# A change to a kernel

A Trainium2 kernel in raw Bass. Each change is traced through the code before it is run; then its result is given, and at the end why.

## The inputs

The reference program's inputs, by name, type and shape:

~~~text
L0_attn_x: float32 [2, 1024, 128]
L0_attn_time_decay: float32 [128]
L0_attn_time_first: float32 [128]
L0_attn_w_tk: float32 [128, 128]
L0_attn_w_tv: float32 [128, 128]
L0_attn_w_tr: float32 [128, 128]
L0_attn_w_ck: float32 [128, 512]
L0_attn_w_cv: float32 [512, 128]
L0_attn_w_cr: float32 [128, 128]
L0_attn_ln1_g: float32 [128]
L0_attn_ln1_b: float32 [128]
L0_attn_ln2_g: float32 [128]
L0_attn_ln2_b: float32 [128]
L0_attn_mix_k: float32 [1, 1, 128]
L0_attn_mix_v: float32 [1, 1, 128]
L0_attn_mix_r: float32 [1, 1, 128]
L0_attn_cmix_k: float32 [1, 1, 128]
L0_attn_cmix_r: float32 [1, 1, 128]
L0_ffn_gw1: float32 [32, 128]
L0_ffn_gb1: float32 [32]
L0_ffn_gw2: float32 [8, 32]
L0_ffn_gb2: float32 [8]
L0_ffn_qWm: float32 [128, 128]
L0_ffn_qU: float32 [8, 128, 16]
L0_ffn_qS: float32 [8, 16]
L0_ffn_qV: float32 [8, 16, 128]
L0_ffn_qb: float32 [128]
L0_ffn_kWm: float32 [128, 128]
L0_ffn_kU: float32 [8, 128, 16]
L0_ffn_kS: float32 [8, 16]
L0_ffn_kV: float32 [8, 16, 128]
L0_ffn_kb: float32 [128]
L0_ffn_vWm: float32 [128, 128]
L0_ffn_vU: float32 [8, 128, 16]
L0_ffn_vS: float32 [8, 16]
L0_ffn_vV: float32 [8, 16, 128]
L0_ffn_vb: float32 [128]
L0_ffn_oWm: float32 [128, 128]
L0_ffn_oU: float32 [8, 128, 16]
L0_ffn_oS: float32 [8, 16]
L0_ffn_oV: float32 [8, 16, 128]
L0_ffn_ob: float32 [128]
~~~

## The kernel

This version passes the check below. Parts that the changes do not touch are left out, as marked.

~~~python
import concourse.bass as bass
from concourse import mybir
from contextlib import ExitStack
B, T, C = 2, 1024, 128
P = 128
TILES = B * T // P
CHUNK = 512
CHUNKS = B * T // CHUNK
HEADS, HD = 16, 8
EXPERTS, RANK, GATE_H = 8, 16, 32
PAIRS = B * HEADS // 2
KEY_TILES = T // P
PARTS = 3
HALF = 64
# ... lines 15 to 21 left out
PV_BANK, A_BANK = 4, 5
# ... lines 23 to 25 left out
FILL_JOBS = {2: [("turn", 0), ("turn", 1)], 5: [("turn", 2), ("turn", 3)], 9: [("values", 0)], 12: [("values", 1)]}
FILL_JOBS.update({15 + 2 * m: [("mixed", m)] for m in range(6)})
FILL_JOBS.update({26: [("late", 0)], 28: [("late", 1)], 30: [("late", 2)], 31: [("late", 3)]})
FILL_JOBS.update({38: [("mixed", 6)], 40: [("mixed", 7)], 42: [("mixed", 8)]})
LATE_JOBS = {2: ("mixed", 9), 3: ("mixed", 10), 9: ("mixed", 11), 10: ("values", 2), 15: ("values", 3)}
# ... lines 31 to 36 stand in the diff
STEPS = PAIRS * KEY_TILES
PRODUCT_STEP = {"mean": 26, "var": 28, "cr": 35, "ck0": 36, "ck1": 37, "ck2": 38, "ck3": 39, "cv": 42}
FAR = 3.0e38
EPS = 1e-5
NEG_INF = -1e38
SCALE = float(HD) ** -0.5
# ... lines 43 to 47 left out
def build(nc, x, cols, mats, rows, gw1, gb1, gw2, gb2, out):
# ... lines 49 to 51 left out
    with ctx:
        def sb(name, shape, dt=F32):
            return ctx.enter_context(nc.sbuf_tensor(name, shape, dt))
        def sem(name):
            return ctx.enter_context(nc.semaphore(name))
# ... lines 57 to 63 left out
        x_sb = sb("x_sb", [P, TILES, C])
# ... lines 65 to 70 left out
        RT = sb("RT", [P, B, T])
        ident = sb("ident", [P, P])
# ... lines 73 to 82 left out
        sums = sb("sums", [P, CHUNKS])
# ... lines 84 to 95 left out
        w_eff = sb("w_eff", [P, 4, B, P])
        work = sb("work", [P, 2, CHUNKS, CHUNK])
        parts = sb("parts", [P, 2, PARTS, CHUNKS, CHUNK], BF16)
        ctx_T, den_T = (parts[:, t, 0:2, :, :].rearrange("p i n t -> p (i n t)").bitcast(F32).rearrange(
            "p (n t) -> p n t", t=CHUNK) for t in range(2))
        V = sb("V", [P, PAIRS, KEY_TILES, 2 * HD])
        q_main = sb("q_main", [P, SETS, T], BF16)
        k_main = sb("k_main", [P, SETS, T], BF16)
        q_tail = sb("q_tail", [P, 2, T], BF16)
        k_tail = sb("k_tail", [P, 2, T], BF16)
        quarter_in = sb("quarter_in", [P, CHUNKS, CHUNK])
        v_op = sb("v_op", [P, 2, KEY_TILES, 2, 32])
        probs = sb("probs", [P, 4, 2, CHUNK])
# ... lines 109 to 114 stand in the diff
        banks = ctx.enter_context(nc.psum_tensor("banks", [P, 8, CHUNK], F32))
        def col(name):
            i = COLS.index(name)
            return col_sb[:, i:i + 1]
        def mat(name):
            return mat_sb[:, MATS.index(name), :]
# ... lines 121 to 123 left out
        gated = sem("gated")
# ... lines 125 to 130 left out
        late_split = sem("late_split")
        h2_carried = sem("h2_carried")
        ctx_copied = sem("ctx_copied")
# ... lines 134 to 136 left out
        v_ready = sem("v_ready")
        v_set = sem("v_set")
        b_ready = sem("b_ready")
        pv_done = sem("pv_done")
        final_ready = sem("final_ready")
        out_done = sem("out_done")
# ... lines 143 to 146 left out
        zeros_ok = sem("zeros_ok")
        eps_ok = sem("eps_ok")
        run_set = sem("run_set")
        rt_ready = sem("rt_ready")
# ... lines 151 to 154 left out
        xob_ready = sem("xob_ready")
# ... lines 156 to 158 left out
        mixed = sem("mixed")
        carried = sem("carried")
        windows = sem("windows")
# ... lines 162 to 181 left out
        kvr_read = sem("kvr_read")
# ... lines 183 to 202 left out
        den_step = sem("den_step")
# ... lines 204 to 209 left out
        weff_ready = sem("weff_ready")
        v_ps = sem("v_ps")
        mean2_ps = sem("mean2_ps")
        cv_ps = sem("cv_ps")
        a_ready = sem("a_ready")
        half_combined = sem("half_combined")
# ... lines 216 to 221 stand in the diff
        rows_ps = sem("rows_ps")
        q_rows_kept = sem("q_rows_kept")
        k_rows_kept = sem("k_rows_kept")
# ... lines 225 to 238 left out
        v_read = sem("v_read")
# ... lines 240 to 242 left out
        main_in = [[sem(f"main_in{s}{e}") for e in range(2)] for s in range(SETS)]
# ... lines 244 to 246 left out
        ctx_out = [sem(f"ctx_out{s}") for s in range(2)]
        attn_in = [sem(f"attn_in{n}") for n in range(CHUNKS)]
# ... lines 249 to 252 left out
        of_hT = hT[:, :, :].rearrange("p b t -> p (b t)")
        (w2, ln_s, den, ecr) = (xn_spare[:, n, :].rearrange("p (b t) -> p b t", b=B) for n in range(CHUNKS))
        (d1, d2, d3, w1) = (work[:, 1, n, :].rearrange("p (b t) -> p b t", b=B) for n in range(CHUNKS))
# ... lines 256 to 261 stand in the diff
        of_u = u_s[:, :, :, :].rearrange("p i b o -> p (i b o)")
        of_mats = mat_sb[:, 0:8, :].rearrange("p m c -> p (m c)")
        late = [of_u[:, 0:CHUNK], of_u[:, CHUNK:], of_mats[:, 0:CHUNK], of_mats[:, CHUNK:]]
        row_of = quarter_in[0:2 * HD, 0, 0:PARTS * P].bitcast(BF16).rearrange("r (t i m) -> r t i m", t=2, i=PARTS)
        h_tok = work[:, 0, :, :].rearrange("p n (k c) -> p (n k) c", c=C)
        h_shift = [xn_spare[:, n, :] for n in range(CHUNKS)]
        mix_slot = [work[:, 1, n, :] for n in range(CHUNKS)]
        ctx_out_T = [xnT[:, n // 2, CHUNK * (n % 2):CHUNK * (n % 2 + 1)] for n in range(CHUNKS)]
        mix_slot += [RT[:, n // 2, CHUNK * (n % 2):CHUNK * (n % 2 + 1)] for n in range(CHUNKS)]
        mix_slot += [work[:, 0, n, :] for n in range(CHUNKS)]
        run = sb("run", [P, 4, B, QT + 1])
        run_max, run_sum, run_acc, h2 = (run[:, i, :, :] for i in range(4))
        def bank(i):
            return banks[:, i, :]
        def columns_of(t, n):
            return t[:, n // 2, CHUNK * (n % 2):CHUNK * (n % 2 + 1)]
        def token_tiles(t):
            return t.rearrange("c (p k) -> c k p", k=CHUNK // P)
# ... lines 280 to 283 left out
        def fill_bank(name):
            return (4 + fill_order.index(name)) % 5
# ... lines 286 to 291 left out
        def flat(t):
            return t[:, :, :].rearrange("p b t -> p (b t)")
        def place_of(u):
# ... lines 295 to 301 stand in the diff
            groups = []
            for half in range(2):
                ahead, unit = divmod(LEAD_UNITS + 2 * (step % KEY_TILES) + half, UNITS)
                n = step // KEY_TILES + 1 + ahead
                at = len(ring)
                if n < PAIRS:
                    ring += [("place", n, 2 * unit), ("place", n, 2 * unit + 1)]
                groups.append(range(at, len(ring)))
            at = len(ring)
            ring += [("job", name, q) for name, q in jobs_at(step)]
            step_ring.append((*groups, range(at, len(ring))))
        def ring_bank(at):
            return bank(A_BANK + at % 3)
        def filled(at):
            return sum(kind == "place" for kind, _, _ in ring[:at + 1])
        def released(at):
            kind, name, q = ring[at]
# ... lines 319 to 325 stand in the diff
        def program(one_step):
            for p in range(PAIRS):
                for step in range(KEY_TILES):
# ... lines 329 to 331 left out
        def _(sp):
            def head_parts(p, e, t):
                head, b = (2 * p + e) % HEADS, 2 * p // HEADS
                return parts[HD * head:HD * head + HD, t, :, 2 * b:2 * b + 2, :].rearrange("d i n t -> d i (n t)")
            def load_pair(p, s, heads=(0, 1)):
                for e in heads:
                    for i, used in enumerate(K_PARTS):
                        here = slice(HALF * e + PARTS * HD * i, HALF * e + PARTS * HD * i + used * HD)
                        sp.dma_start(q_main[here, s, :], head_parts(p, e, 0)[:, i:i + 1, :].to_broadcast([HD, used, T])
                                     ).then_inc(main_in[s][e], 16)
                        sp.dma_start(k_main[here, s, :], head_parts(p, e, 1)[:, 0:used, :]
                                     ).then_inc(main_in[s][e], 16)
            def load_tails(p, s):
                for e in range(2):
                    last = slice(HALF * e, HALF * e + HD)
                    sp.dma_start(q_tail[last, s, :], head_parts(p, e, 0)[:, 2, :]).then_inc(tail_in[s], 16)
                    sp.dma_start(k_tail[last, s, :], head_parts(p, e, 1)[:, 2, :]).then_inc(tail_in[s], 16)
            def place_max(p, s, some=range(PARTS)):
                sp.wait_ge(turn_read, p + 1)
# ... lines 351 to 357 left out
            def store_ctx(p, s):
                sp.wait_ge(ctx_copied, p + 2)
                sp.dma_start(ctx_dram[bass.ds(p, 1), :, :].rearrange("o r t -> (o r) t"), ctx_sb[:, s % 2, :]
                             ).then_inc(ctx_out[s % 2], 16)
            xv = x.rearrange("b (n p k) c -> (b n) p k c", p=P, k=CHUNK // P)
            for n in (0, 2):
                sp.dma_start(x_sb[:, 4 * n:4 * n + 4, :], xv[n]).then_inc(x_in[n], 16)
            sp.wait_ge(x_in[2], 16)
            sp.dma_start(mat_sb[:, 0:MOE, :], mats[:, 0:MOE, :]).then_inc(moe_in, 16)
            sp.dma_start(mat_sb[:, MOE:, :], mats[:, MOE:, :]).then_inc(rest_in, 16)
            sp.wait_ge(cleared, 1)
            sp.wait_ge(keys_set, 1)
            for j in range(CHUNKS):
                sp.wait_ge(part_ready[j], PARTS)
            load_tails(0, 0)
            load_pair(1, 1)
            load_pair(2, 2)
            sp.wait_ge(v_ready, 2)
# ... lines 376 to 384 stand in the diff
                    if p + 3 == PAIRS // 2:
                        sp.wait_ge(late_split, CHUNKS)
                    sp.wait_ge(b_ready, p * 16 + 1)
                    load_pair(p + 3, (p + 3) % SETS, heads=(0,))
                if p + 1 < PAIRS:
                    if p + 1 == PAIRS // 2:
                        sp.wait_ge(v_ready, CHUNKS)
                    sp.wait_ge(pv_done, p * 8 + 1)
                    stage_v(p + 1, (p + 1) % SETS)
                    load_tails(p + 1, (p + 1) % 2)
# ... lines 395 to 418 stand in the diff
        @block.gpsimd
        def _(pool):
            g = nc.gpsimd
            g.memset(ident[:, :], 0.0).then_inc(consts, 1)
            g.memset(eps_c[:, :], EPS).then_inc(eps_ok, 1)
            pool.wait_ge(consts, 1)
            g.affine_select(out=ident[:, :], in_=ident[:, :], compare_op=ALU.not_equal, fill=1.0, base=0,
# ... lines 426 to 429 left out
            pool.wait_ge(consts, 3)
            g.affine_select(out=lower[:, :, :], in_=lower[:, :, :], compare_op=ALU.is_gt, fill=0.0, base=0,
                            pattern=[[1, EXPERTS], [-1, EXPERTS]], channel_multiplier=0).then_inc(lower_ok, 1)
# ... lines 433 to 438 stand in the diff
            g.memset(run[:, 1, :, QT:QT + 1], 1.0)
            g.memset(run[:, 2:4, :, QT:QT + 1], 0.0).then_inc(run_set, 1)
            for s in range(2):
                g.memset(ctx_sb[:, s, 0:1], 0.0).then_inc(ctx_out[s], 1)
# ... lines 443 to 446 left out
            g.memset(v_op[:, :, :, :, HD:HD + 1], 1.0).then_inc(v_set, 1)
            for b in range(B):
                of_b = slice(TILES // B * b, TILES // B * (b + 1))
# ... lines 450 to 456 left out
            for n in CHUNK_ORDER:
                of_n = slice(4 * n, 4 * n + 4)
                g.tensor_tensor(h_tok[:, of_n, :], xn_tok[:, of_n, :], rstd2[:, of_n].rearrange(
                    "p (k o) -> p k o", o=1).to_broadcast([P, CHUNK // P, C]), ALU.mult).then_inc(h_tok_ready, 1)
# ... lines 461 to 464 left out
            def take_shift(u):
                n = CHUNK_ORDER[u]
                pool.wait_ge(h_ready, max(u + 1, CHUNK_ORDER.index(n - n % 2) + 1))
                g.tensor_tensor(h_shift[n], shifted(n, 0), shifted(n, 1), ALU.subtract).then_inc(h_diff, 1)
            def mix_tokens(u):
                n = CHUNK_ORDER[u]
                for m in range(3 * u, 3 * u + 3):
                    pool.wait_ge(h_scaled, m + 1)
                    g.tensor_tensor(mix_slot[m], mix_slot[m], shifted(n, 1), ALU.add).then_inc(h_mixed, 1)
            def bias_v(n):
                here = V[:, 8 * (n // 2):8 * (n // 2) + 8, 4 * (n % 2):4 * (n % 2) + 4, :]
                pool.wait_ge(v_read, n + 1)
                g.tensor_tensor(here, here, vb_ob[:, 0:1, :].rearrange("p o (r w) -> p r o w", w=2 * HD).to_broadcast(
                    [P, 8, 4, 2 * HD]), ALU.add).then_inc(v_ready, 1)
            def split_late(j):
# ... lines 480 to 488 left out
                g.tensor_tensor(m2, late[j], m1, ALU.subtract).then_inc(late_split, 1)
# ... lines 490 to 504 left out
            def branch(t, q):
                if t == 1:
                    if q == 2:
                        pool.wait_ge(kvr_read, 3 * CHUNKS)
# ... lines 509 to 513 left out
                    g.tensor_tensor(ends[:, :, 0], ends[:, :, QT], zero_c[:, 0:1].to_broadcast([P, 3 * B]),
                                    ALU.add).then_inc(carried, 1)
                    for window, whole in ((k_q, k_of), (gate_q, gate_of), (v_q, v_of), (x_q, xnT[:, :, :])):
                        g.tensor_copy(window[:, :, :], whole[:, :, bass.ds(q * QT, QT)]).then_inc(windows, 1)
                before, after = run_max[:, :, 0:QT], run_max[:, :, 1:]
                if t == 4:
                    pool.wait_ge(run_max_ready, q * 2 + 2)
                    pool.wait_ge(windows, q * 4 + 1)
# ... lines 522 to 525 left out
                if t == 13:
                    pool.wait_ge(exponents, q * 3 + 3)
                    pool.wait_ge(log_sum, q + 1)
                    g.tensor_tensor(d3[:, :, :], d3[:, :, :], ln_s[:, :, :], ALU.add).then_inc(pp_less_k, 1)
# ... lines 530 to 535 left out
                if t == 16:
                    pool.wait_ge(weights_ready, q * 4 + 2)
                    pool.wait_ge(windows, q * 4 + 4)
                    g.tensor_tensor(ev[:, :, :], hi_u[:, :, :], v_q[:, :, :], ALU.mult).then_inc(ev_ready, 1)
                if t == 18:
                    pool.wait_ge(weights_ready, q * 4 + 4)
                    g.tensor_tensor(den[:, :, :], lo_y[:, :, :], hi_y[:, :, :], ALU.add).then_inc(den_ready, 1)
                    g.tensor_tensor(num[:, :, :], hi_y[:, :, :], v_q[:, :, :], ALU.mult).then_inc(y_terms, 1)
                if t == 19:
                    pool.wait_ge(acc_ready, q * 2 + 2)
                    g.tensor_tensor(ev[:, :, :], lo_y[:, :, :], run_acc[:, :, 0:QT], ALU.mult).then_inc(y_terms, 1)
                    pool.wait_ge(y_terms, q * 2 + 2)
                    g.tensor_tensor(num[:, :, :], num[:, :, :], ev[:, :, :], ALU.add).then_inc(num_ready, 1)
                if t == 20:
                    pool.wait_ge(log_den, q + 1)
                    g.tensor_tensor(den[:, :, :], den[:, :, :], gate_q[:, :, :], ALU.add).then_inc(log_both, 1)
                if t == 22:
                    pool.wait_ge(num_ready, q + 1)
                    pool.wait_ge(rec_ready, q + 1)
                    g.tensor_tensor(num[:, :, :], num[:, :, :], rec[:, :, :], ALU.mult).then_inc(ry_ready, 1)
                    pool.wait_ge(ry_ready, q + 1)
                    g.tensor_tensor(x1[:, :, :], num[:, :, :], x_q[:, :, :], ALU.add).then_inc(x1_ready, 1)
# ... lines 558 to 585 left out
                if t == PRODUCT_STEP["cv"] + 1:
# ... lines 587 to 590 left out
                    for b in range(B):
                        last = g.tensor_tensor(there[:, b, :, :], x1[:, b, :].rearrange("c (p k) -> c p k", k=CHUNK // P),
                                               gx[:, b, :].rearrange("c (p k) -> c p k", k=CHUNK // P), ALU.add)
                    last.then_inc(rt_ready, 1)
                    here = x_sb[:, 4 * q:4 * q + 4, :]
# ... lines 596 to 613 left out
            def one_step(p, step):
                now = p * KEY_TILES + step
# ... lines 616 to 625 left out
        def _(act):
# ... lines 627 to 659 left out
            a.activation(gate_h[:, :], banks[0:GATE_H, 4, 0:B], ACT.Relu, bias=gb1_sb[:, 0:1],
                         scale=1.0 / T).then_inc(gate_h_ready, 1)
# ... lines 662 to 698 left out
            def keep_v(n, src):
                act.wait_ge(v_ps, n + 1)
                here = V[:, 8 * (n // 2):8 * (n // 2) + 8, 4 * (n % 2):4 * (n % 2) + 4, :]
                a.copy(here.rearrange("p r k w -> p k r w"), src.rearrange(
                    "p (k r w) -> p k r w", k=CHUNK // P, w=2 * HD)).then_inc(v_read, 1)
            def scale_shift(u):
                act.wait_ge(h_diff, u + 1)
                for m in range(3 * u, 3 * u + 3):
                    a.activation(mix_slot[m], h_shift[CHUNK_ORDER[u]], ACT.Copy,
                                 scale=col("mix_" + "kvr"[m % 3])).then_inc(h_scaled, 1)
            def keep_kvr(m, src):
                n = CHUNK_ORDER[m // 3]
                there, func, scale = ((k_all, ACT.Copy, 1.0), (v_all, ACT.Copy, 1.0), (gate_all, ACT.Exp, -1.0))[m % 3]
                act.wait_ge(kvr_ps, m + 1)
                a.activation(there[n], src, func, scale=scale).then_inc(kvr_read, 1)
            def keep_gate(u):
                n = CHUNK_ORDER[u]
                act.wait_ge(kvr_read, 3 * u + 3)
                a.activation(gate_all[n], gate_all[n], ACT.Ln, bias=1.0).then_inc(gate_ready, 1)
# ... lines 718 to 722 left out
            def copy_turned(p):
# ... lines 724 to 726 left out
                a.copy(max_rows[:, p % 2, :], banks[0:32 * PARTS, PV_BANK, 0:P]).then_inc(turn_read, 1)
# ... lines 728 to 753 left out
            def branch(t, q):
                if t in (5, 6):
                    d, w = ((d1, w1), (d2, w2))[t - 5]
                    act.wait_ge(exponents, q * 3 + t - 4)
                    a.activation(w[:, :, :], d[:, :, :], ACT.Exp, bias=col("decay")).then_inc(decays_ready, 1)
                if t == 12:
                    act.wait_ge(sum_ready, q * 2 + 2)
                    a.activation(ln_s[:, :, :], run_sum[:, :, 0:QT], ACT.Ln).then_inc(log_sum, 1)
                if 14 <= t < 18:
                    weight, sign, bias = weights[t - 14]
                    act.wait_ge(clipped, q * 4 + t - 13)
                    a.activation(weight[:, :, :], weight[:, :, :], ACT.Exp, scale=sign, bias=bias).then_inc(weights_ready, 1)
                if t == 19:
                    act.wait_ge(den_ready, q + 1)
                    a.activation(den[:, :, :], den[:, :, :], ACT.Ln).then_inc(log_den, 1)
                if t == 21:
                    act.wait_ge(log_both, q + 1)
                    a.activation(rec[:, :, :], den[:, :, :], ACT.Exp, scale=-1.0).then_inc(rec_ready, 1)
# ... lines 772 to 775 left out
                if t == PRODUCT_STEP["var"] + 1:
                    act.wait_ge(log_var_q, q + 1)
                    a.activation(rs2[:, :, :], rs2[:, :, :], ACT.Exp, scale=-0.5).then_inc(rs2_ready, 1)
# ... lines 779 to 782 left out
                if t == PRODUCT_STEP["cr"] + 1:
                    act.wait_ge(cr_step, q * 2 + 1)
                    a.activation(ecr[:, :, :], ecr[:, :, :], ACT.Ln, bias=1.0).then_inc(cr_step, 1)
                if t == PRODUCT_STEP["cr"] + 2:
                    act.wait_ge(cr_step, q * 2 + 2)
                    a.activation(ecr[:, :, :], ecr[:, :, :], ACT.Exp, scale=-1.0).then_inc(cr_ready, 1)
# ... lines 789 to 797 left out
            def exps(p, step):
                for h in range(2):
                    act.wait_ge(b_ready, p * 16 + 2 * step + h + 1)
                    a.activation(probs[:, (2 * step + h) % 4, :, :], banks[:, 2 * h:2 * h + 2, :],
                                 ACT.Exp).then_inc(b_read, 1)
            def copy_ctx(p, s, before):
                act.wait_ge(pv_done, (p + 1) * 8)
                act.wait_ge(ctx_out[s % 2], before * 16 + 1)
                a.copy(ctx_sb[:, s % 2, :], bank(PV_BANK)).then_inc(ctx_copied, 1)
            def one_step(p, step):
                now = p * KEY_TILES + step
                exps(p, step)
                if step == 0 and p > 0:
                    copy_ctx(p - 1, p - 1, (p - 1) // 2)
                for t, q in quarters_at(now):
                    branch(t, q)
                if now in LATE_GATES:
                    keep_gate(LATE_GATES[now])
                if now in LATE_JOBS:
                    what, of = LATE_JOBS[now]
                    (keep_kvr if what == "mixed" else keep_v)(of, ring_bank(ring.index(("job", what, of))))
# ... lines 819 to 830 stand in the diff
            v.memset(k_tail[:, :, :], 1.0).then_inc(keys_set, 1)
            def normalise(n):
                for i in range(4 * n, 4 * n + 4):
                    v.tensor_scalar(xn_tok[:, i, :], x_sb[:, i, :], moments[:, i, 0:1], rstd[:, i:i + 1],
                                    ALU.subtract, ALU.mult).then_inc(xn_ready, 1)
            def measure(n):
                dve.wait_ge(x_in[n], 16)
                for i in range(4 * n, 4 * n + 4):
                    v.bn_stats(stats[:, i, :], x_sb[:, i, :]).then_inc(stats_ready, 1)
# ... lines 840 to 875 left out
            v.tensor_scalar(gates_r[:, :, :], gexp[:, :].rearrange("b (e o) -> b e o", o=1).to_broadcast(
                [B, EXPERTS, RANK]), gsum[:, 0:1], None, ALU.mult).then_inc(gates_ready, 1)
# ... lines 878 to 890 left out
            def add_main(i):
                dve.wait_ge(weff_ps, i + 1)
                at, half = WEFF_AT[i]
                v.tensor_tensor(w_eff[:, i, :, :], bank(at)[:, B * P * half:B * P * (half + 1)].rearrange(
                    "p (b o) -> p b o", b=B), mat("qkvo"[i] + "W").rearrange("p (u o) -> p u o", u=1).to_broadcast(
                    [P, B, P]), ALU.add).then_inc(weff_ready, 1)
# ... lines 897 to 917 left out
            v.tensor_copy(k_main[:, 0, 0:CHUNK], bank(2)).then_inc(k_rows_kept, 1)
            dve.wait_ge(rows_ps, 4)
            v.tensor_copy(q_main[:, 0, CHUNK:], bank(1)).then_inc(q_rows_kept, 1)
            def scan(b, out_, c0, data1, op0, op1, done):
                v.tensor_tensor_scan(out_[:, b, 1:], c0[:, b, :], data1, out_[:, b, 0:1], op0, op1).then_inc(done, 1)
            def branch(t, q):
                if t in (2, 3):
                    dve.wait_ge(carried, q + 1)
                    dve.wait_ge(windows, q * 4 + 1)
# ... lines 927 to 930 left out
                if t == 16:
                    dve.wait_ge(ev_ready, q + 1)
                    for b in range(B):
                        scan(b, run_acc, lo_u, ev[:, b, :], ALU.mult, ALU.add, acc_ready)
                if t == PRODUCT_STEP["mean"]:
                    dve.wait_ge(mean2_ps, q + 1)
                    v.tensor_tensor(flat(xc2), flat(x1), ring_bank(ring.index(("job", "mean", q))), ALU.subtract
                                    ).then_inc(centred2, 1)
                if t == PRODUCT_STEP["cv"]:
                    dve.wait_ge(cr_ready, q + 1)
# ... lines 941 to 946 stand in the diff
                u = 16 * e + 2 * c + h
                dve.wait_ge(a_ready, filled(at))
                v.tensor_reduce(half_max[:, n % 2, u:u + 1], ring_bank(at), axis=AX.X, op=ALU.max).then_inc(a_read, 1)
# ... lines 950 to 957 left out
            def one_step(p, step):
                now = p * KEY_TILES + step
                for at in (*step_ring[now][0], *step_ring[now][1]):
# ... lines 961 to 980 stand in the diff
            pe.wait_ge(ident_ok, 1)
            def warm(times):
                for _ in range(times):
                    mm(bank(7)[:, 0:P], neg_ident[:, :], neg_ident[:, :], start=True, stop=True)
            def turn_x(n):
                for k in range(CHUNK // P):
                    last = nc.tensor.transpose(token_tiles(bank(n))[:, k, :], xn_tok[:, 4 * n + k, :], ident[:, :])
                last.then_inc(x_transposed, 1)
# ... lines 989 to 996 left out
            for h in range(CHUNKS // B):
                last = mm(banks[0:GATE_H, 4, 0:B], gw1_sb[:, :], of_b[:, h, :], start=(h == 0), stop=(h == 1))
            last.then_inc(gate_h_ps, 1)
# ... lines 1000 to 1013 left out
            def project(j):
                t, n = part_bank(j, 0)
                mm(bank(j), w_eff[:, t, 0, :], columns_of(xnT, n), start=True, stop=True).then_inc(left_ps[j], 1)
# ... lines 1017 to 1025 left out
            pe.wait_ge(weff_ready, 1)
            project(0)
            project(1)
            pe.wait_ge(weff_ready, 2)
# ... lines 1030 to 1052 left out
            def turn_h(u):
# ... lines 1054 to 1056 left out
                for k in range(CHUNK // P):
                    last = nc.tensor.transpose(token_tiles(bank(h_bank(u)))[:, k, :], h_tok[:, 4 * n + k, :], ident[:, :])
                last.then_inc(h_transposed, 1)
            def values_of(n, dst):
                pe.wait_ge(weff_ready, 3)
                for k in range(CHUNK // P):
                    at = CHUNK * (n % 2) + P * k
                    last = mm(dst[:, P * k:P * k + P], xnT[:, n // 2, at:at + P], w_eff[:, 2, n // 2, :],
                              start=True, stop=True)
                last.then_inc(v_ps, 1)
            def mix_product(m, dst):
                pe.wait_ge(rest_in, 16)
                pe.wait_ge(h_mixed, m + 1)
                mm(dst, mat("t" + "kvr"[m % 3]), mix_slot[m], start=True, stop=True).then_inc(kvr_ps, 1)
# ... lines 1071 to 1076 left out
            def pair_rows(j):
                t, n = part_bank(j, 0)
                pe.wait_ge(part_ready[j], PARTS)
                for i in range(PARTS):
                    last = mm(bank(j), row_of[:, t, i, :], parts[0:2 * HD, t, i, n, :], start=(i == 0),
                              stop=(i == PARTS - 1))
                last.then_inc(rows_ps, 1)
            for j in (0, 2, 3, 1):
                pair_rows(j)
            pe.wait_ge(weff_ready, 4)
            pe.wait_ge(keys_set, 1)
            def fill_place(at):
                _, n, k = ring[at]
                s, dst = n % SETS, ring_bank(at)
# ... lines 1091 to 1096 left out
                elif n > 0 and k < 2:
                    pe.wait_ge(main_in[s][e], (n // SETS + (s > 0)) * 96)
# ... lines 1099 to 1101 left out
            def turn_max(p):
                pe.wait_ge(max_part, p * 4 + 4)
                for i in range(PARTS):
                    last = mm(banks[32 * i:32 * i + 32, PV_BANK, 0:P], max_op[:, p % 2, i, :], neg_ident[:, :],
                              start=(p == 0), stop=True, skip_group_check=True)
                last.then_inc(turn_ps, 1)
            def between(at):
# ... lines 1109 to 1111 left out
                for what, of in FILL_JOBS.get(at, ()):
                    if what == "turn":
                        turn_h(of)
                    elif what == "values":
                        bank_free(f"v{of}")
                        values_of(of, bank(v_bank(of)))
                    elif what == "mixed":
                        bank_free(f"kvr{of}")
                        mix_product(of, bank(kvr_bank(of)))
                    else:
                        project_late(of)
            for at in range(OPENING):
                fill_place(at)
                between(at)
# ... lines 1126 to 1131 stand in the diff
                pe.wait_ge(*released(at - 3))
                def columns(weights, moving, start=True, stop=True):
                    for g in range(0, P, 32):
                        last = mm(dst[g:g + 32, :], weights[:, g:g + 32], moving, start=start, stop=stop)
                    return last
                if name == "mixed":
# ... lines 1138 to 1143 stand in the diff
                elif name == "var":
                    pe.wait_ge(squared2, q + 1)
                    columns(mean_w, flat(sq2)).then_inc(var2_ps, 1)
                elif name == "cr":
                    pe.wait_ge(mixed, q * 2 + 1)
                    columns(mat("cr"), flat(mix_in[0])).then_inc(cr_ps, 1)
                elif name == "cv":
                    for i in range(4):
                        pe.wait_ge(kk_ready, q * 4 + i + 1)
                        last = columns(mat(f"cv{i}"), flat(kk[i]), start=(i == 0), stop=(i == 3))
                    last.then_inc(cv_ps, 1)
                else:
                    pe.wait_ge(mixed, q * 2 + 2)
                    columns(mat(name), flat(mix_in[1])).then_inc(ck_ps, 1)
            def scores(p, s, step, h):
                if p > 0 or step > 0:
                    pe.wait_ge(b_read, p * 16 + 2 * step + h - 1)
                for q_rows, k_rows, used in ((q_main, k_main, HALF), (q_tail, k_tail, MAX_ROW + PARTS)):
                    for e in range(2):
                        at = s if q_rows is q_main else s % 2
                        last = mm(bank(2 * h + e), k_rows[HALF * e:HALF * e + used, at, P * step:P * step + P],
                                  q_rows[HALF * e:HALF * e + used, at, CHUNK * h:CHUNK * h + CHUNK],
                                  start=(q_rows is q_main), stop=(q_rows is q_tail))
                last.then_inc(b_ready, 1)
            def values(p, s, step):
# ... lines 1169 to 1171 left out
                for e in range(2):
                    for h in range(2):
                        g = 32 * (2 * e + h)
                        last = mm(banks[g:g + 32, PV_BANK, :], v_op[:, s % 2, step, e, :],
                                  probs[:, (2 * step + h) % 4, e, :], start=(step == 0), stop=True,
                                  skip_group_check=True)
                last.then_inc(pv_done, 1)
            def one_step(p, step):
# ... lines 1180 to 1189 left out
                if step == 1:
                    pe.wait_ge(v_in[p % 2], (p // 2 + 1) * 16)
                    pe.wait_ge(ctx_copied, p + 1)
                if step == TURN_STEP + 1 and p + 1 < PAIRS:
                    pe.wait_ge(turn_read, p + 2)
                if step > 0:
                    values(p, s, step - 1)
                elif p > 0:
                    values(p - 1, (p - 1) % SETS, KEY_TILES - 1)
                if step == TURN_STEP and p + 1 < PAIRS:
                    turn_max(p + 1)
                for at in jobs:
                    product(at)
            program(one_step)
# ... lines 1204 to 1218 stand in the diff
    import concourse.bacc as bacc
    from concourse.bass_utils import run_bass_kernel_spmd
    def arr(name):
        return np.asarray(inputs[name])
# ... lines 1223 to 1253 left out
~~~

## The check

Each version is built for the chip and then run in the instruction-level simulator with its race detector on. The run must end, and the outputs must be finite and agree with the reference within bounds. A version can fail by a data race, a semaphore race, a deadlock, NaN or inf, wrong values, a read of memory that it has not written, or a refusal by the build. The simulator fills memory that was never written with NaN and refuses most reads of bytes that still belong to an earlier tile.

## Change 1, to the kernel above

~~~diff
--- before.py
+++ after.py
@@ -31,6 +31,9 @@
 LATE_GATES = {2: 2, 12: 3}
 LATE_SPLITS = {2: 0, 5: 1, 8: 2, 10: 3}
 LATE_VALUES = {11: 2, 16: 3}
+OUT_JOBS = {122: 0, 125: 1}
+NORMALISED = {118: 0, 119: 1, 124: 2, 125: 3}
+EARLY = P - 2 * HD
 SETS = 4
 QUARTERS, QT = 4, 256
 GAP = 26
@@ -109,6 +112,7 @@
         half_max = sb("half_max", [P, 2, KEY_TILES * 2 * 2])
         max_left = sb("max_left", [P, 2, KEY_TILES * 2])
         max_op = sb("max_op", [P, 2, PARTS, 32], BF16)
+        w_last = sb("w_last", [P, P])
         max_rows = sb("max_rows", [32 * PARTS, 2, P], BF16)
         ctx_sb = sb("ctx_sb", [P, 2, CHUNK])
         ctx_dram = nc.dram_tensor("ctx_dram", [PAIRS, P, CHUNK], F32).ap()
@@ -216,6 +220,11 @@
         turn_ps = sem("turn_ps")
         attn_ready = sem("attn_ready")
         final_ps = sem("final_ps")
+        last_in = sem("last_in")
+        last_den = sem("last_den")
+        last_rec = sem("last_rec")
+        last_ready = sem("last_ready")
+        recip_ready = sem("recip_ready")
         neg_ident_ok = sem("neg_ident_ok")
         rows_cleared = sem("rows_cleared")
         row_of_set = sem("row_of_set")
@@ -256,6 +265,7 @@
         kk = [work[:, 0, n, :].rearrange("p (b t) -> p b t", b=B) for n in range(CHUNKS)]
         (x1, xc2, sq2) = (of_hT[:, CHUNK * n:CHUNK * (n + 1)].rearrange("p (b t) -> p b t", b=B) for n in range(3))
         (k_q, v_q, gate_q, x_q) = (quarter_in[:, n, :].rearrange("p (b t) -> p b t", b=B) for n in range(CHUNKS))
+        last_r, last_T = work[:, 1, 0, :], work[:, 1, 1, :]
         lo_u, hi_u, lo_y, hi_y, ev, num, rec = d1, d2, w1, w2, k_q, ln_s, den
         rs2, dh, gx = sq2, sq2, ecr
         mix_in = [xc2, dh]
@@ -295,7 +305,8 @@
             return u % 2, u // 4, u // 2 % 2
         def jobs_at(step):
             here = [(name, q) for q in range(QUARTERS) for name, t in PRODUCT_STEP.items() if q * GAP + t == step]
-            return here + ([LATE_JOBS[step]] if step in LATE_JOBS else [])
+            here += [LATE_JOBS[step]] if step in LATE_JOBS else []
+            return here + ([("out", OUT_JOBS[step])] if step in OUT_JOBS else [])
         ring, step_ring = [], []
         ring += [("place", *divmod(at, A_PLACES)) for at in range(OPENING)]
         for step in range(STEPS):
@@ -319,7 +330,7 @@
             if kind == "place":
                 return a_read, filled(at)
             taken_by = {"mean": (centred2, q + 1), "var": (log_var_q, q + 1), "cr": (cr_step, 2 * q + 1),
-                        "cv": (gated, q + 1), "mixed": (kvr_read, q + 1), "values": (v_read, q + 1)}
+                        "cv": (gated, q + 1), "mixed": (kvr_read, q + 1), "values": (v_read, q + 1), "out": (final_ready, q + 1)}
             return taken_by[name] if name in taken_by else (relu_ready, q * 4 + int(name[2:]) + 1)
         def quarters_at(step):
             return [(step - q * GAP, q) for q in reversed(range(QUARTERS)) if step >= q * GAP]
@@ -376,9 +387,35 @@
             sp.wait_ge(v_set, 2)
             stage_v(0, 0)
             place_max(0, 0, range(2))
+            sp.wait_ge(weff_ready, 4)
+            sp.wait_ge(zeros_ok, 1)
+            for e in range(2):
+                for h in range(2):
+                    g = 32 * (2 * e + h)
+                    sp.dma_start(w_last[g:g + HD, :], w_eff[EARLY + HD * e:EARLY + HD * (e + 1), 3, 1, :]
+                                 ).then_inc(last_in, 16)
+            def load_contexts(b, heads):
+                for s in range(2):
+                    sp.wait_ge(ctx_out[s], 16 * ((b * (PAIRS // 2) + heads // 2 + 1 - s) // 2) + 1)
+                for hs in range(2):
+                    at = (b * (HEADS // 2) * 4 + hs) * 32 * CHUNK
+                    head_step = 2 * 32 * CHUNK
+                    sp.dma_start(den_T[0:HD * heads, 2 * b + hs, :], bass.AP(
+                        ctx_dram.tensor, at + HD * CHUNK, [[head_step, heads], [0, HD], [1, CHUNK]])
+                    ).then_inc(attn_in[2 * b + hs], 16)
+                    sp.dma_start(ctx_T[0:HD * heads, 2 * b + hs, :], bass.AP(
+                        ctx_dram.tensor, at, [[head_step, heads], [CHUNK, HD], [1, CHUNK]])
+                    ).then_inc(attn_in[2 * b + hs], 16)
             def one_step(p, step):
                 if step == 0 and p > 0:
                     store_ctx(p - 1, (p - 1) % SETS)
+                if step == 0 and p == PAIRS - 2:
+                    for s in range(SETS):
+                        for e in range(2):
+                            sp.wait_ge(main_in[s][e], (PAIRS // SETS - (s == 0)) * 96)
+                    load_contexts(0, HEADS)
+                if step == 0 and p == PAIRS - 1:
+                    load_contexts(1, HEADS - 2)
                 if step != 1:
                     return
                 if p + 3 < PAIRS:
@@ -395,24 +432,9 @@
                     place_max(p + 1, (p + 1) % SETS)
                 if p + 3 < PAIRS:
                     load_pair(p + 3, (p + 3) % SETS, heads=(1,))
-            def load_contexts(b):
-                for s in range(2):
-                    sp.wait_ge(ctx_out[s], 16 * (PAIRS // 4) * (b + 1) + 1)
-                for hs in range(2):
-                    at = (b * (HEADS // 2) * 4 + hs) * 32 * CHUNK
-                    head_step = 2 * 32 * CHUNK
-                    sp.dma_start(den_T[:, 2 * b + hs, :], bass.AP(
-                        ctx_dram.tensor, at + HD * CHUNK, [[head_step, HEADS], [0, HD], [1, CHUNK]])
-                    ).then_inc(attn_in[2 * b + hs], 16)
-                    sp.dma_start(ctx_T[:, 2 * b + hs, :], bass.AP(
-                        ctx_dram.tensor, at, [[head_step, HEADS], [CHUNK, HD], [1, CHUNK]])
-                    ).then_inc(attn_in[2 * b + hs], 16)
             program(one_step)
-            load_contexts(0)
-            store_ctx(PAIRS - 1, SETS - 1)
-            load_contexts(1)
             ov = out.rearrange("b (n p k) c -> (b n) p k c", p=P, k=CHUNK // P)
-            for n in range(CHUNKS):
+            for n in range(CHUNKS - 1):
                 sp.wait_ge(final_ready, n + 1)
                 sp.dma_start(ov[n], x_sb[:, 4 * n:4 * n + 4, :]).then_inc(out_done, 16)
             sp.wait_ge(out_done, 16 * CHUNKS)
@@ -433,6 +455,7 @@
             g.affine_select(out=neg_ident[:, :], in_=neg_ident[:, :], compare_op=ALU.not_equal, fill=-1.0, base=0,
                             pattern=[[-1, P]], channel_multiplier=1).then_inc(neg_ident_ok, 1)
             g.memset(zero_c[:, :], 0.0)
+            g.memset(w_last[:, :], 0.0)
             g.memset(max_op[:, :, :, :], 0.0).then_inc(zeros_ok, 1)
             g.memset(hT[:, :, 0:1], 0.0)
             g.memset(run[:, 0, :, QT:QT + 1], NEG_INF)
@@ -819,12 +842,12 @@
                 if step == TURN_STEP and p + 1 < PAIRS:
                     copy_turned(p + 1)
             program(one_step)
-            copy_ctx(PAIRS - 1, SETS - 1, (PAIRS - 1) // 2)
-            for n in range(CHUNKS):
-                act.wait_ge(attn_in[n], 32)
-                a.activation(den_T[:, n, :], den_T[:, n, :], ACT.Ln).then_inc(den_step, 1)
-                act.wait_ge(den_step, 2 * n + 1)
-                a.activation(den_T[:, n, :], den_T[:, n, :], ACT.Exp, scale=-1.0).then_inc(den_step, 1)
+            act.wait_ge(pv_done, PAIRS * 8)
+            act.wait_ge(ctx_out[1], (PAIRS - 1) // 2 * 16 + 1)
+            a.copy(ctx_sb[:, 1, :].rearrange("c (k p) -> c k p", p=P), token_tiles(bank(PV_BANK))).then_inc(ctx_copied, 1)
+            act.wait_ge(final_ready, CHUNKS)
+            act.dma_start(out.rearrange("b (n p k) c -> (b n) p k c", p=P, k=CHUNK // P)[CHUNKS - 1],
+                          x_sb[:, 4 * (CHUNKS - 1):, :]).then_inc(out_done, 16)
         @block.vector
         def _(dve):
             v = nc.vector
@@ -941,6 +964,24 @@
                     dve.wait_ge(cv_ps, q + 1)
                     v.tensor_tensor(flat(gx), ring_bank(ring.index(("job", "cv", q))), flat(ecr), ALU.mult
                                     ).then_inc(gated, 1)
+            def normalise_ctx(n):
+                rows = P if n < 2 else EARLY
+                if n == 0:
+                    dve.wait_ge(windows, QUARTERS * 4)
+                    dve.wait_ge(v_ready, CHUNKS)
+                    dve.wait_ge(late_split, CHUNKS)
+                dve.wait_ge(attn_in[n], 32)
+                v.reciprocal(den_T[0:rows, n, :], den_T[0:rows, n, :]).then_inc(recip_ready, 1)
+                dve.wait_ge(recip_ready, n + 1)
+                v.tensor_tensor(ctx_out_T[n][0:rows, :].rearrange("c (k p) -> c p k", k=CHUNK // P),
+                                ctx_T[0:rows, n, :].rearrange("c (p k) -> c p k", k=CHUNK // P),
+                                den_T[0:rows, n, :].rearrange("c (p k) -> c p k", k=CHUNK // P), ALU.mult
+                                ).then_inc(attn_ready, 1)
+            def add_out(n, src):
+                dve.wait_ge(xob_ready, n + 1)
+                dve.wait_ge(final_ps, n + 1)
+                here = x_sb[:, 4 * n:4 * n + 4, :].rearrange("p k c -> p (k c)")
+                v.tensor_tensor(here, here, src, ALU.add).then_inc(final_ready, 1)
             def read_place(at):
                 _, n, k = ring[at]
                 e, c, h = place_of(k)
@@ -961,20 +1002,21 @@
                     read_place(at)
                 for t, q in quarters_at(now):
                     branch(t, q)
+                if now in NORMALISED:
+                    normalise_ctx(NORMALISED[now])
+                if now in OUT_JOBS:
+                    add_out(OUT_JOBS[now], ring_bank(ring.index(("job", "out", OUT_JOBS[now]))))
             program(one_step)
-            dve.wait_ge(xob_ready, CHUNKS)
-            for b in range(B):
-                for n in (2 * b, 2 * b + 1):
-                    dve.wait_ge(attn_in[n], 32)
-                    dve.wait_ge(den_step, 2 * n + 2)
-                    v.tensor_tensor(ctx_out_T[n].rearrange("c (k p) -> c p k", k=CHUNK // P),
-                                    ctx_T[:, n, :].rearrange("c (p k) -> c p k", k=CHUNK // P),
-                                    den_T[:, n, :].rearrange("c (p k) -> c p k", k=CHUNK // P), ALU.mult
-                                    ).then_inc(attn_ready, 1)
-                for n in (2 * b, 2 * b + 1):
-                    dve.wait_ge(final_ps, n + 1)
-                    here = x_sb[:, 4 * n:4 * n + 4, :].rearrange("p k c -> p (k c)")
-                    v.tensor_tensor(here, here, bank(n), ALU.add).then_inc(final_ready, 1)
+            dve.wait_ge(last_den, 1)
+            for i in range(2):
+                at = slice(2 * P * i, 2 * P * (i + 1))
+                v.reciprocal(last_r[:, at], banks[:, 0, at]).then_inc(last_rec, 1)
+            for i in range(2):
+                at = slice(2 * P * i, 2 * P * (i + 1))
+                dve.wait_ge(last_rec, i + 1)
+                v.tensor_tensor(last_T[:, at], ctx_sb[:, 1, at], last_r[:, at], ALU.mult).then_inc(last_ready, 1)
+            add_out(2, bank(2))
+            add_out(3, bank(3))
         @block.tensor
         def _(pe):
             mm = nc.tensor.matmul
@@ -1126,6 +1168,18 @@
             pe.wait_ge(kvr_read, 9)
             pe.wait_ge(late_read, CHUNKS)
             pe.wait_ge(v_read, 2)
+            def turn_rt(n, dst):
+                for k in range(CHUNK // P):
+                    mm(dst[:, P * k:P * k + P], columns_of(RT, n)[:, P * k:P * k + P], ident[:, :],
+                       start=(k == 0), stop=False)
+            def project_ctx(n, dst):
+                rows = P if n < 2 else EARLY
+                pe.wait_ge(attn_ready, n + 1)
+                for k in range(CHUNK // P):
+                    last = mm(dst[:, P * k:P * k + P], ctx_out_T[n][0:rows, P * k:P * k + P],
+                              w_eff[0:rows, 3, n // 2, :], start=False, stop=(n < 2 and k == 3))
+                if n < 2:
+                    last.then_inc(final_ps, 1)
             def product(at):
                 _, name, q = ring[at]
                 dst = ring_bank(at)
@@ -1138,6 +1192,10 @@
                     mix_product(q, dst)
                 elif name == "values":
                     values_of(q, dst)
+                elif name == "out":
+                    pe.wait_ge(rt_ready, 2 * q + 2)
+                    turn_rt(q, dst)
+                    project_ctx(q, dst)
                 elif name == "mean":
                     pe.wait_ge(x1_ready, q + 1)
                     columns(mean_w, flat(x1)).then_inc(mean2_ps, 1)
@@ -1204,15 +1262,23 @@
             values(PAIRS - 1, SETS - 1, KEY_TILES - 1)
             pe.wait_ge(b_read, PAIRS * 2 * KEY_TILES)
             pe.wait_ge(rt_ready, QUARTERS)
-            for n in range(CHUNKS):
-                for k in range(4):
-                    mm(bank(n)[:, P * k:P * k + P], columns_of(RT, n)[:, P * k:P * k + P], ident[:, :],
-                       start=(k == 0), stop=False)
-            for n in range(CHUNKS):
-                pe.wait_ge(attn_ready, n + 1)
-                for k in range(4):
-                    last = mm(bank(n)[:, P * k:P * k + P], ctx_out_T[n][:, P * k:P * k + P],
-                              w_eff[:, 3, n // 2, :], start=False, stop=(k == 3))
+            turn_rt(2, bank(2))
+            turn_rt(3, bank(3))
+            pe.wait_ge(ctx_copied, PAIRS + 1)
+            for g in range(0, P, 32):
+                last = mm(banks[g:g + 32, 0, :], ident[g:g + 32, g + HD:g + HD + 1].to_broadcast([32, 32]),
+                          ctx_sb[g:g + 32, 1, :], start=True, stop=True)
+            last.then_inc(last_den, 1)
+            project_ctx(2, bank(2))
+            project_ctx(3, bank(3))
+            pe.wait_ge(last_in, 64)
+            for n in (2, 3):
+                for k in range(CHUNK // P):
+                    pe.wait_ge(last_ready, k // 2 + 1)
+                    for e in range(2):
+                        g = 32 * (2 * e + n - 2)
+                        last = mm(bank(n)[:, P * k:P * k + P], last_T[g:g + 32, P * k:P * k + P], w_last[g:g + 32, :],
+                                  start=False, stop=(k == 3 and e == 1))
                 last.then_inc(final_ps, 1)
 def kernel(**inputs):
     import numpy as np
~~~

### Trace

1. The hunks, in order.
- Constants: `OUT_JOBS`, `NORMALISED`, `EARLY` = 112.
- `w_last` [128,128] fp32, 512 bytes per partition.
- Five semaphores.
- Views `last_r` = `work[:, 1, 0]` and `last_T` = `work[:, 1, 1]`.
- `jobs_at` adds "out" ring jobs; `released` maps them to `final_ready`.
- SP fills `w_last`, loads contexts inside the program and stores three output chunks instead of four.
- Pool clears `w_last`.
- ACT copies the last context in turned order, drops Ln/Exp and issues the fourth output store.
- DVE normalises early with `reciprocal` and adds `out` in the loop, with a tail for pair 15.
- PE gets `turn_rt`, `project_ctx`, the out job and a tail in banks 0, 2 and 3.

2. `w_last`. Pool clears it just before the `max_op` memset that raises `zeros_ok`. SP waits `zeros_ok` 1 and `weff_ready` 4, then makes four DMAs of 8 rows. For e=0, h=0, g=0 it takes rows 112..119; for e=1, h=1, g=96 it takes rows 120..127. Pair 15 is heads 14 and 15 of b=1, hence `w_eff[..., 3, 1, :]`. The total is 4·16 = 64, which `pe.wait_ge(last_in, 64)` meets. `weff_ready` 4 depends on no later SP work: SP already passed `turn_read` 1 in `place_max(0, 0, ...)`.

3. Can contexts land on `parts` while `load_pair` still reads it? `ctx_T` and `den_T` cover parts 0 and 1. At p=14, step 0, SP waits `main_in[s][e]` for 288 when s=0 (pairs 4, 8, 12) and 384 otherwise. Each load adds 3·2·16 = 96 per e, and the last load was issued at p=12. Later `load_tails` calls read part 2 only. The late split was waited for at p+3 = 8. The reads are finished.

4. Context counts. `load_contexts(0, 16)`: s=0 gives 16·(9//2)+1 = 65, s=1 gives 16·(8//2)+1 = 65; these are pairs 0,2,4,6 and 1,3,5,7. `load_contexts(1, 14)`: s=0 gives 16·8+1 = 129 (even pairs to 14), s=1 gives 16·7+1 = 113 (odd pairs to 13). `store_ctx(14)` is issued just before, so 129 is reachable. Each copy waits for the earlier store of its slot, so no two stores fill one count. Fourteen heads give 112 rows.

5. DVE normalisation. Steps 118 and 119 use n=0,1, after the loads at step 112; steps 124 and 125 use n=2,3, after the loads at step 120. `ctx_out_T` lies in `xnT`. Its window reads end at `windows` 16 (last at step 79), its value products at `v_ready` 4 and its late projections at `late_split` 4, all awaited at n=0. `recip_ready` n+1 orders the in-place reciprocal. ACT, PE and SP reach pair 14's store without DVE work from step 124, so no cycle appears.

6. Ring. The final entries, places aside, are ck0..ck3 at 114..117, cv at 120, out0 at 122, out1 at 125. `released(at - 3)` for out0 is ck2 (`relu_ready` 15), for out1 ck3 (16). Three consecutive entries take different banks. RT chunk 0 needs quarters 0 and 1 (`rt_ready` 2), chunk 1 needs quarters 2 and 3 (`rt_ready` 4, Pool step 121). The first `turn_rt` matmul clears the bank, the others overwrite their columns, and `project_ctx` adds. `final_ps` reaches 1 and 2, and `add_out` waits 1 and 2. `xob_ready` n+1 is waited per chunk; its increments are in omitted lines.

7. Last copy. ACT waits `pv_done` 128 and `ctx_out[1]` 113, then writes slot 1 with column 128k+p taken from 4p+k. That is the order of `ctx_out_T`. `ctx_copied` starts at 1, as `store_ctx` needing p+2 implies, so 17 means pair 15 is copied.

8. Denominators. For each g, the stationary operand is a 32-fold repeat of the ident column with its one at row g+8, so every row of that quadrant receives row g+8. Bank 0 is free after `b_read` 256. All 128 rows are written before the DVE reciprocals. Non-head rows meet zero rows of `w_last`; the clearing of other `v_op` columns is in omitted lines, behind `v_set` 2.

9. `last_r` and `last_T` reuse d1 and d2. Their last quarter ends near step 100; Pool's read of `hi_u` precedes `ev_ready` 4, which DVE waited for, and the `lo_u` scans' `acc_ready` 8, awaited by Pool, comes back to DVE through Pool's `x1_ready` 4 and PE's `mean2_ps` 4. `last_ready` 1 covers columns 0..255 and k=0,1; 2 covers k=2,3.

10. Final accumulation on PE. For n=2, k=0:
`last_T[g:g + 32, ...]`, `w_last[g:g + 32, :]` with g=0, then g=64. For n=3: g=32, then g=96. Both matmuls have K=32, M=128 and write `bank(n)[:, P * k:P * k + P]`, all four quadrants. The row tile follows the operand's start partition, so e=0 and e=1 are different row tiles aimed at one bank and the same 128 columns. Does something order them? The only wait between them is none: `last_ready` stands outside the e loop.

11. Does PE queue order close that? The Trainium skill's PSUM page says two TensorE writes from different row tiles of one tiling mode into one bank and quadrant raise `PSUM_COLLISION` at 4 or more fp32 columns; software must keep them apart. Here 128 columns are written. Its TensorE page has such matmuls start about 4 ns apart, running together, so in-order completion does not separate their writes. The passing code's `scores` gives its two row halves separate banks, `2 * h + e`. The denominator matmuls also use four row tiles in bank 0, but in different quadrants, the milder form. Whether the simulator models the row-tile case is not shown.

12. Output. `final_ready` reaches 4. SP stores chunks 0..2, ACT stores chunk 3 after `final_ready` 4, and `out_done` 64 counts all four. Pair 15's store is gone together with its waits. SBUF grows by 512 bytes; the total cannot be formed from the printed lines.

13. Weighing. Counts, token order and buffer reuse hold, including the riskiest reuse, contexts over `parts`, closed by the `main_in` waits. The one open fault is step 10: overlapping row tiles accumulating into one bank and quadrant with nothing between them. If the detector covers it, a PSUM bank conflict is the first failure; if it takes PE queue order as sufficient, the version would pass. The forecast leans to the conflict, with much doubt.

Verdict before the run: it fails with a data race (chance of passing: 48 in 100).

### Result

The version failed with a data race.

~~~text
PsumBankConflict: PSUM bank conflict (core 0): PE WRITE(banks) and the earlier PE WRITE(banks) both use PSUM bank 2, partitions 0-31, and nothing orders them: the earlier instruction is PE instruction #2465 and engine PE is only synchronized with PE instructions through #2456. PSUM collision: two Tensor Engine matmuls from different row tiles (stationary operands at SBUF partitions 0 and 64, tiling mode 32x128) write the same PSUM bank quadrant (partitions 0-127 and 0-127) without ordering. The PE array runs different row tiles of one tiling mode concurrently; on trn2 this is NRT error 1004 (PSUM_COLLISION) at 4 or more fp32 columns per matmul and silently wrong sums at 1-2 columns.
Prior Instruction I-6944 :  PE Matmult wait:S[last_ready]>=1 out=[dt.float32@banks_set+1024:[[4096, 128], [1, 128]]] in=[dt.float32@w_last_set:[[128, 32], [1, 128]], dt.float32@work_set+2560:[[4096, 32], [1, 128]]] start_tensor_calc=False stop_tensor_calc=False tile_size=(32, 128) tile_position=(0, 0) 
Current Instruction I-6945 :  PE Matmult out=[dt.float32@banks_set+1024:[[4096, 128], [1, 128]]] in=[dt.float32@w_last_set+8192:[[128, 32], [1, 128]], dt.float32@work_set+264704:[[4096, 32], [1, 128]]] start_tensor_calc=False stop_tensor_calc=False tile_size=(32, 128) tile_position=(64, 0) 
~~~

## Trying a fix

Step 10 found it: #2465 (stationary partition 0) and the next matmul (partition 64) write bank 2 from two 32x128 row tiles, with PE synchronized only through #2456. The repair must complete each bank's e=0 matmuls before e=1; `last_den` can carry that wait.

~~~diff
--- before.py
+++ after.py
@@ -1273,12 +1273,16 @@
             project_ctx(3, bank(3))
             pe.wait_ge(last_in, 64)
-            for n in (2, 3):
-                for k in range(CHUNK // P):
-                    pe.wait_ge(last_ready, k // 2 + 1)
-                    for e in range(2):
-                        g = 32 * (2 * e + n - 2)
+            for e in range(2):
+                for n in (2, 3):
+                    g = 32 * (2 * e + n - 2)
+                    for k in range(CHUNK // P):
+                        pe.wait_ge(last_ready, k // 2 + 1)
                         last = mm(bank(n)[:, P * k:P * k + P], last_T[g:g + 32, P * k:P * k + P], w_last[g:g + 32, :],
                                   start=False, stop=(k == 3 and e == 1))
-                last.then_inc(final_ps, 1)
+                    if e == 1:
+                        last.then_inc(final_ps, 1)
+                if e == 0:
+                    last.then_inc(last_den, 1)
+                    pe.wait_ge(last_den, 2)
 def kernel(**inputs):
     import numpy as np
~~~

Each pass gives bank 2 one row tile and bank 3 another, and `last_den` 2 completes the first pass before the second. DVE's wait for 1 precedes `last_ready`, hence the new increment. `final_ps` still ends at 4, and no memory or semaphore is added. The remaining risk is a fault so far hidden: bank 3 goes from 112-row matmuls to the tile at partition 32, or something in the output tail. Chance of passing: 82 in 100.

The patched version passed the check.

The run confirms that the wait on `last_den` orders the two row tiles within banks 2 and 3, and that the added increment brings no semaphore race; the patched version was not run on a chip. The patch cures the fault. "The repair must complete each bank's e=0 matmuls" is too strong: one full-height matmul per column block would also do, with weights that are zero outside the rows of that chunk's two heads. `w_last` as filled holds the rows of both chunks, so each chunk would need its own copy. Given up is the overlap of the e=1 matmuls with the e=0 ones, across banks too.

## Why change 1 failed

The rule is in the Trainium skill's PSUM page: matmuls in different row tiles of one tiling mode may not write one bank and quadrant at the same time, and software has to keep them apart. PE queue order is not enough.

Before the change the tail had no such pair: each column block of a bank took its context from one matmul over all 128 rows, with pair 15's heads already in `ctx_out_T`. Splitting pair 15 off brought the short operands in.

A chip would be harmed: by the PSUM page, error 1004 at 4 or more columns. No chip run is shown.

The trace in hindsight. The forecast was right. Step 10 decided it, with step 11 supplying the rule. The result settles the doubt of steps 11 and 13: the detector does cover row tiles in one bank and quadrant. The patched version's pass shows no second fault behind the first.

Step 6's "final entries" and its `released` targets rest on left-out lines, since `LEAD_UNITS` decides whether place entries still interleave after ck2. Step 8 leans on unseen `v_op` clearing, and step 6 on unseen `xob_ready` increments. The other counts recount correctly: `last_in` 64, `main_in` 288 and 384, `ctx_out` 65, 129 and 113, `out_done` 64.

To carry over. When a change brings in matmuls over fewer rows of the array, compare the start partitions of their SBUF operands. Different row tiles of one tiling mode that write one bank and quadrant, in the same columns or not, need an order beyond PE queue order. Separate banks, or one full-height matmul with zero weight rows, avoid the pair.
